# A change to a kernel

A Trainium2 kernel in raw Bass. Each change is traced through the code before it is run; then its result is given, and at the end why.

## The inputs

From the reference program:

~~~python
kernel_name = 'mk_gnn_resnorm_d1_gnn_r8_a9337d'
_drawn_inputs = setup_inputs
def setup_inputs(seed: int=0):
    np.random.seed(seed)
    _w = jnp.asarray
    def _rec_inputs():
        import jax
        import jax.numpy as jnp
        _gk = jax.random.key(seed)
        x = -0.000202 + 1 * jax.random.normal(jax.random.fold_in(_gk, 1), (12500, 64), jnp.float32)
        _s = jax.random.randint(jax.random.fold_in(_gk, 2), (100000,), 0, 12500, jnp.int32)
        _d = jax.random.randint(jax.random.fold_in(_gk, 3), (100000,), 0, 12500, jnp.int32)
        _loop = jnp.arange(12500, dtype=jnp.int32)
        src = jnp.concatenate([_s, _d, _loop])
        dst = jnp.concatenate([_d, _s, _loop])
        _o = jnp.argsort(dst, stable=True)
        src = src[_o]
        dst = dst[_o]
        edge_attr_16 = -5.3897e-05 + 0.999841 * jax.random.normal(jax.random.fold_in(_gk, 11), (212500, 16), jnp.float32)
        return (x, src, dst, edge_attr_16)
    x, src, dst, edge_attr_16 = _rec_inputs()
    def _L0_gnn_setup():
        import jax, jax.numpy as jnp
        import numpy as np
        N, E, D, ED, H, O = (12500, 200000, 64, 16, 64, 64)
        key = jax.random.key(seed)
        ks = jax.random.split(key, 8)
        fan_in = 2 * D + ED
        s = 1.0 / np.sqrt(fan_in)
        return {'x': jax.random.normal(ks[0], (N, D), dtype=jnp.float32), 'edge_attr': jax.random.normal(ks[1], (E, ED), dtype=jnp.float32), 'edge_index': jax.random.randint(ks[2], (2, E), 0, N, dtype=jnp.int32), 'W1': jax.random.normal(ks[3], (fan_in, H), dtype=jnp.float32) * s, 'b1': jnp.zeros((H,), dtype=jnp.float32), 'W2': jax.random.normal(ks[4], (2 * H + ED, H), dtype=jnp.float32) * s, 'b2': jnp.zeros((H,), dtype=jnp.float32), 'W3': jax.random.normal(ks[5], (2 * H + ED, O), dtype=jnp.float32) * s, 'b3': jnp.zeros((O,), dtype=jnp.float32)}
    _L0_gnn_all = _L0_gnn_setup()
    _L0_gnn_in = {k: v for k, v in _L0_gnn_all.items() if k in ('W1', 'b1', 'W2', 'b2', 'W3', 'b3')}
    del _L0_gnn_all
    return {'x': x, 'src': src, 'dst': dst, 'edge_attr_16': edge_attr_16, 'L0_gnn_W1': _L0_gnn_in['W1'], 'L0_gnn_b1': _L0_gnn_in['b1'], 'L0_gnn_W2': _L0_gnn_in['W2'], 'L0_gnn_b2': _L0_gnn_in['b2'], 'L0_gnn_W3': _L0_gnn_in['W3'], 'L0_gnn_b3': _L0_gnn_in['b3']}
def setup_inputs(seed=0):
    import zlib
    import numpy as np
    out = dict(_drawn_inputs(seed))
    spreads = {'L0_gnn_b1': (0.0, 0.1), 'L0_gnn_b2': (0.0, 0.577), 'L0_gnn_b3': (0.0, 0.8)}
    factors = {}
    for name, (base, spread) in spreads.items():
        noise = np.random.default_rng([zlib.crc32(name.encode()), seed]).standard_normal(out[name].shape)
        drawn = base * np.exp(spread * noise) if base else spread * noise
        out[name] = jnp.asarray(drawn.astype(out[name].dtype))
    for name, factor in factors.items():
        out[name] = (out[name] * factor).astype(out[name].dtype)
    return out
~~~

## The kernel

This version passes the check below. Parts that the changes do not touch are left out, as marked.

~~~python
import concourse.bass as bass
from concourse import mybir
from contextlib import ExitStack
def gnn_kernel(nc, x, src, dst, edge_attr, weights, out):
    fp32 = mybir.dt.float32
    bf16 = mybir.dt.bfloat16
    fp16 = mybir.dt.float16
    fp8 = mybir.dt.float8e4
    i32 = mybir.dt.int32
    u8 = mybir.dt.uint8
    ALU = mybir.AluOpType
    ACT = mybir.ActivationFunctionType
    X = mybir.AxisListType.X
    N, D = x.shape
    E, ED = edge_attr.shape
    P = nc.NUM_PARTITIONS
    LAYERS = len(weights)
    L = 125
    TILES = N // L
    T = 4
    B = T * L
    BATCHES = TILES // T
    W = 5
    CHUNKS = B // W
    ALL_CHUNKS = N // W
    KEYS = TILES * W
# ... lines 27 to 51 stand in the diff
    EPS = 1e-5
    DMA = 16
    LOWS = 5
    KEY_RING = 6
    RING = 4
    BUILD = 5
# ... lines 58 to 66 stand in the diff
    counts = nc.dram_tensor("counts", (BATCHES, L, WORDS), bf16).ap()
    parts_d = [nc.dram_tensor(f"parts_{n}", (N, PARTS * D), bf16).ap() for n in range(LAYERS)]
    attr_sums = nc.dram_tensor("attr_sums", (BATCHES, AROWS, B), fp32).ap()
    starts_d = nc.dram_tensor("starts", (ALL_CHUNKS,), fp32).ap()
    deg_d = nc.dram_tensor("deg", (N,), fp32).ap()
    slow_acc = nc.dram_tensor("slow_acc", (N, S), fp32).ap()
    ctx = ExitStack()
    with ctx:
        def sb(name, shape, dt=fp32):
            return ctx.enter_context(nc.sbuf_tensor(name, shape, dt))
        def sem(name):
            return ctx.enter_context(nc.semaphore(name))
# ... lines 79 to 87 stand in the diff
        lows = second.rearrange("p (b c) -> p b c", b=BATCHES)[:, :, 2 * CHUNKS:3 * CHUNKS]
        assert 3 * CHUNKS <= SLOT
        from_one = sb("from_one", [P, KEYS], fp16)
        ident = sb("ident", [P, P])
        is_key_flat = sb("is_key", [P, KEY_RING * (COLS + 1)], bf16)
# ... lines 93 to 106 stand in the diff
        acc_sb = acc_flat[:, :]
        own_sb = sb("own_sb", [OWN, 2, B])
        h_rows = sb("h_rows", [L, 2, T, D])
        node_rows = sb("node_rows", [L, 2, T, D])
        z = sb("z", [L, T, D])
        left = sb("left", [L, T, D])
        deg = sb("node_deg", [L, TILES])
        often = sb("often", [L, BATCHES])
# ... lines 115 to 131 left out
        at = TILES * D * 4
# ... lines 133 to 146 left out
        group_len = own_sb[0:1, 0, 0:GROUPS]
# ... lines 148 to 150 left out
        ps = ctx.enter_context(nc.psum_tensor("ps", [P, 8, BANK], fp32))
        build = ps[:, 0:BUILD, :]
        def acc_ps(g, at=slice(0, DENSE)):
            return ps[:, 5 if g < BATCHES or g % 2 else 0, at]
        turn_ps = ps[0:D, 6, 0:B]
        z_ps = ps[0:L, 6, 0:T * D].rearrange("p (t d) -> p t d", d=D)
        attr_ps = ps[D:OWN, 7, 0:B]
# ... lines 158 to 187 left out
        far_src_loaded = [sem(f"far_src_loaded{k}") for k in range(2)]
        far_landed = [sem(f"far_landed{k}") for k in range(2)]
        parts_stored = [sem(f"parts_stored{n}") for n in range(LAYERS)]
        attr_landed = [sem(f"attr_landed{s}") for s in range(RING)]
        masked = sem("masked")
        deg_kept = sem("deg_kept")
        rows_scaled = sem("rows_scaled")
        attr_split = sem("attr_split")
        attr_left = sem("attr_left")
        attr_summed = sem("attr_summed")
        far_summed = sem("far_summed")
# ... lines 199 to 212 left out
        h_loaded = [sem(f"h_loaded{k}") for k in range(2)]
# ... lines 214 to 217 left out
        conv_taken = sem("conv_taken")
        parts_ready = sem("parts_ready")
        nodes_ready = sem("nodes_ready")
        nodes_stored = [sem(f"nodes_stored{k}") for k in range(2)]
# ... lines 222 to 228 left out
        LAST = (LAYERS - 1) * BATCHES
        def slow_buf(at, width, dt=fp32, rows=P):
# ... lines 231 to 286 left out
        def slow_sp(sp):
            sp.wait_ge(slow_cleared, 1)
            for layer, (w, b) in enumerate(weights):
# ... lines 290 to 294 left out
                def turn(i, n, count):
# ... lines 296 to 306 left out
                with sp.Fori(0, TILES) as t:
# ... lines 308 to 314 left out
                    sp.dma_start(table[bass.ds(t * L, L), :], slow_out).then_inc(slow_stored, DMA)
            sp.wait_ge(slow_stored, (LAYERS * TILES + 1) * DMA)
        def slow_pool(pool):
            for layer in range(LAYERS):
                pool.wait_ge(slow_zeroed, (layer + 1) * DMA)
                def turn(i, n, count):
# ... lines 321 to 323 left out
                    nc.gpsimd.indirect_dma_start(
                        slow_rows[0:count, 0:D], None, feats[layer],
                        bass.IndirectOffsetOnAxis(ap=slow_src[0:count, 0:1], axis=0)).then_inc(slow_gathered[layer], DMA)
                    nc.gpsimd.indirect_dma_start(
                        slow_old[0:count, :], None, slow_acc,
                        bass.IndirectOffsetOnAxis(ap=slow_dst[0:count, 0:1], axis=0)).then_inc(slow_gathered[layer], DMA)
# ... lines 330 to 340 left out
        def slow_dve(dve):
# ... lines 342 to 344 left out
            for layer in range(LAYERS):
                def turn(i, n, count):
# ... lines 347 to 351 left out
                    nc.vector.tensor_scalar(slow_same[0:count, 0:count], slow_turn_ps[0:count, 0:count],
                                            slow_dst_f[0:count, 0:1], None, ALU.is_equal).then_inc(slow_same_ready, 1)
# ... lines 354 to 360 left out
                with dve.Fori(0, TILES) as t:
# ... lines 362 to 373 left out
                    else:
# ... lines 375 to 380 left out
                        nc.vector.tensor_reduce(var[:, 0:1], slow_sq, axis=X, op=ALU.add).then_inc(slow_var, 1)
                        dve.wait_ge(slow_std, t + 1)
                        ordered_step(nc.vector.reciprocal(rstd[:, 0:1], std[:, 0:1]), 7)
                        nc.vector.tensor_scalar(slow_out, slow_z, rstd[:, 0:1], None, ALU.mult).then_inc(slow_ready, 1)
        def slow_pe(pe):
            for layer in range(LAYERS):
                def turn(i, n, count):
# ... lines 388 to 405 left out
        def load_h(engine, g):
            layer, b = divmod(g, BATCHES)
            if g >= 2:
                engine.wait_ge(turned, g - 1)
            if layer:
                engine.wait_ge(nodes_stored[(g - BATCHES) % 2], ((g - BATCHES) // 2 + 1) * 2 * DMA)
            table = rows_d[layer - 1][b, :, :, :] if layer else x[b * B:(b + 1) * B, :].rearrange("(t p) d -> p t d", p=L)
            for r in range(2):
                rows = slice(ROWS[r], ROWS[r + 1])
                engine.dma_start(h_rows[rows, g % 2, :, :], table[rows, :, :]).then_inc(h_loaded[g % 2], DMA)
        def load_attr(engine, g):
            b = g % BATCHES
            engine.wait_ge(attr_stored[b % 2], (b // 2 + 1) * DMA)
            if g < BATCHES + 2:
                engine.wait_ge(attr_stored[g % 2], ((g - 2) // 2 + 1) * DMA)
            engine.wait_ge(conv_ready, g - 1)
            engine.dma_start(own_sb[D:OWN, g % 2, :], attr_sums[b, :, :]).then_inc(attr_loaded[g % 2], DMA)
        def load_x(engine, g):
            b = g - LAST
            if b >= 2:
                engine.wait_ge(nodes_ready, g - 1)
            table = x[b * B:(b + 1) * B, :].rearrange("(t p) d -> p t d", p=L)
            for r in range(2):
                rows = slice(ROWS[r], ROWS[r + 1])
                engine.dma_start(x_rows[rows, g % 2, :, :], table[rows, :, :]).then_inc(x_loaded[g % 2], DMA)
        def store_nodes(engine, g):
# ... lines 432 to 436 left out
            engine.wait_ge(nodes_ready, g + 1)
            for r in range(2):
                rows = slice(ROWS[r], ROWS[r + 1])
                engine.dma_start(table[rows, :, :], node_rows[rows, g % 2, :, :]).then_inc(nodes_stored[g % 2], DMA)
        def store_attr(engine, b):
            engine.wait_ge(attr_kept, b + 1)
            engine.dma_start(attr_sums[b, :, :], own_sb[D:OWN, b % 2, :]).then_inc(attr_stored[b % 2], DMA)
        def store_parts(engine, g):
            layer, b = divmod(g, BATCHES)
            engine.wait_ge(parts_ready, g + 1)
            table = parts_d[layer + 1][b * B:(b + 1) * B, :].rearrange("(t p) c -> p t c", p=L)
            for r in range(2):
                rows = slice(ROWS[r], ROWS[r + 1])
                engine.dma_start(table[rows, :, :],
# ... lines 451 to 461 stand in the diff
        @block.sync
        def _(sp):
            every = dst[0:STEPS * P].rearrange("(k e) -> e k", e=P)
            with nc.allow_non_contiguous_dma("every P-th target"):
                sp.dma_start(table[:, 0:STEPS], every[0:1, :]).then_inc(table_loaded, DMA)
                sp.dma_start(table[:, STEPS:STEPS + 1], dst[STEPS * P:STEPS * P + 1].rearrange("(a e) -> a e", a=1)
                             ).then_inc(table_loaded, DMA)
            sp.dma_start(x_stage, x.rearrange("(t p) d -> p t d", p=L)).then_inc(x_staged, DMA)
            for n, (w, b) in enumerate(weights):
# ... lines 471 to 474 left out
                for part in range(PARTS):
                    sp.dma_start(w_own[n][D + part * ED:D + (part + 1) * ED, :], w[2 * D:2 * D + ED, :]).then_inc(w_loaded, DMA)
            def load_block(g, q):
# ... lines 478 to 485 left out
                for r in range(2):
                    rows = slice(ROWS[r], ROWS[r + 1])
# ... lines 488 to 490 left out
                load_h(sp, g)
            sp.wait_ge(starts_ready, 1)
# ... lines 493 to 500 stand in the diff
            sp.dma_start(deg_rows, deg_d.rearrange("(t l) -> t l", l=L)).then_inc(deg_loaded, DMA)
            def load_group(n):
                s = n % RING
                if n >= RING:
# ... lines 505 to 522 stand in the diff
                rows = slice(ROWS[r], ROWS[r + 1])
                sp.dma_start(x_table[rows, :, :], parts[rows, 0, :, :, :].rearrange("p t a d -> p t (a d)")
# ... lines 525 to 528 left out
            for n in range(RING - 1):
                load_group(n)
            for g in range(BATCHES):
                for k in range(PER_BATCH):
                    n = g * PER_BATCH + k + RING - 1
# ... lines 534 to 544 stand in the diff
                            load_block(BATCHES, q)
                if g >= 1:
# ... lines 547 to 553 left out
            for k in range(2):
                sp.wait_ge(nodes_stored[k], (ALL + 1 - k) // 2 * 2 * DMA)
# ... lines 556 to 560 left out
        def _(pool):
# ... lines 562 to 572 left out
            for k in range(LISTS):
                nc.gpsimd.indirect_dma_start(
                    windows[:, k, :], None, one_by_one(dst),
                    bass.IndirectOffsetOnAxis(ap=base_ints[:, k:k + 1], axis=0)).then_inc(windows_landed, DMA)
            pool.wait_ge(starts_ready, 1)
            for edges, into, landed in ((dst, dst_w, dst_landed), (src, src_w, src_landed)):
                for k in range(LISTS):
# ... lines 580 to 660 stand in the diff
                slow_pool(pool)
        @block.scalar
        def _(act):
# ... lines 664 to 668 left out
            for n in range(2 * LISTS // T):
                act.wait_ge(keys_turned, n + 1)
                which, q = divmod(n, LISTS // T)
                into = (keys, lows)[which][:, q * in_bank:(q + 1) * in_bank, :]
# ... lines 673 to 675 left out
            def keep_counts(b, n):
                c = b * BUILDS + n
                if n == 0 and b >= 2:
                    act.wait_ge(counts_stored[b % 2], b // 2 * 2 * DMA)
                    act.wait_ge(applied, b - 1)
                    act.wait_ge(often_seen, b - 1)
                act.wait_ge(built, c + 1)
                nc.scalar.activation(blocks[0:L, b % 2, :, n * W:(n + 1) * W],
                                     build[0:L, c % BUILD, 0:COLS].rearrange("p (t w) -> p t w", w=W), ACT.Copy,
                                     saturate=True).then_inc(kept, 1)
            def store_counts(b):
                act.wait_ge(kept, (b + 1) * BUILDS)
                for r in range(2):
# ... lines 689 to 705 stand in the diff
                nc.scalar.copy(own_sb[0:D, g % 2, :], turn_ps).then_inc(h_kept, 1)
                if g + 2 < ALL:
                    load_h(act, g + 2)
                    load_attr(act, g + 2)
                if g >= LAST:
                    act.wait_ge(var_ready, g - LAST + 1)
# ... lines 712 to 717 stand in the diff
                    load_x(act, g + 2)
            act.wait_ge(bad_ready, 1)
            worse = act.value_load(bad[0:1, 0:1], min_val=0, max_val=1)
# ... lines 721 to 723 left out
        def _(dve):
            steps = [0]
            def ordered(ins):
                ins.then_inc(dve_step, 1)
                steps[0] += 1
                dve.wait_ge(dve_step, steps[0])
# ... lines 730 to 748 left out
            nc.vector.tensor_tensor(x_stage, x_stage, parts[0:L, 0, :, 0, :], ALU.subtract).then_inc(x_left, 1)
            dve.wait_ge(windows_landed, LISTS * DMA)
            for k in range(LISTS):
                last = nc.vector.tensor_scalar(valid[:, k, :], windows[:, k, :], first_node[:, k:k + 1], 0.0,
                                               ALU.is_lt, ALU.add, accum_out=fine[:, k:k + 1])
            ordered(last)
            ordered(nc.vector.tensor_tensor(starts, coarse, fine, ALU.add))
            nc.vector.tensor_scalar(start_ints[:, :], starts, float(E - P), None, ALU.min).then_inc(starts_ready, 1)
            dve.wait_ge(x_mid, 1)
            nc.vector.tensor_tensor(parts[0:L, 0, :, 2, :], x_stage, parts[0:L, 0, :, 1, :], ALU.subtract
# ... lines 759 to 765 stand in the diff
            dve.wait_ge(dst_landed, LISTS * DMA)
            ordered(nc.vector.tensor_tensor(
                rel, dst_w, first_node.rearrange("p (k a) -> p k a", a=1).to_broadcast([L, LISTS, P]), ALU.subtract))
            for r in range(W):
                ordered(nc.vector.tensor_scalar(valid, rel, float(r), None, ALU.is_equal))
                ordered(nc.vector.tensor_reduce(deg_chunk[:, :, r], valid, axis=X, op=ALU.add))
# ... lines 772 to 784 left out
            def make_low(b, n):
                m = (b * BUILDS + n) // LOWS
                if m >= 2:
                    dve.wait_ge(built, (m - 1) * LOWS)
                nc.vector.tensor_tensor(
# ... lines 790 to 792 left out
                    ALU.is_equal)
            def make_key(b, n):
                c = b * BUILDS + n
                if c >= KEY_RING:
                    dve.wait_ge(built, c - KEY_RING + 1)
                nc.vector.tensor_scalar(is_key[:, c % KEY_RING, 0:KEYS], from_one[:, :], keys[:, b, n:n + 1],
# ... lines 799 to 833 stand in the diff
            def keep_attr(b):
                dve.wait_ge(attr_summed, (b + 1) * PER_BATCH)
                if b >= 2:
                    dve.wait_ge(attr_stored[b % 2], b // 2 * DMA)
                nc.vector.tensor_copy(own_sb[D:OWN, b % 2, :], attr_ps).then_inc(attr_kept, 1)
            def keep_h(g):
                dve.wait_ge(turned, g + 1)
# ... lines 841 to 847 stand in the diff
                dve.wait_ge(conv_ready, g + 1)
                if g:
                    dve.wait_ge(*((parts_ready, g) if g <= LAST else (nodes_ready, g)))
                if 1 <= g <= LAST:
                    dve.wait_ge(nodes_ready, g)
                nc.vector.tensor_copy(z[:, :, :], z_ps).then_inc(conv_taken, 1)
                dve.wait_ge(conv_taken, g + 1)
                if layer < LAYERS - 1:
# ... lines 856 to 860 left out
                    nc.vector.tensor_tensor(to[2], left[:, :, :], to[1], ALU.subtract).then_inc(parts_ready, 1)
# ... lines 862 to 869 left out
                nc.vector.tensor_reduce(var[:, :], left[:, :, :], axis=X, op=ALU.add).then_inc(var_ready, 1)
                dve.wait_ge(std_ready, n + 1)
                ordered(nc.vector.reciprocal(rstd[:, :], std[:, :]))
                dve.wait_ge(nodes_stored[g % 2], g // 2 * 2 * DMA)
                nc.vector.tensor_tensor(node_rows[:, g % 2, :, :], z[:, :, :], per_node(rstd[:, :]), ALU.mult
                                        ).then_inc(nodes_ready, 1)
            def find_bad():
                dve.wait_ge(deg_kept, 1)
                nc.vector.tensor_reduce(flag_rows[:, 0:1], often[:, :], axis=X, op=ALU.max)
                nc.vector.tensor_reduce(flag_rows[:, 1:2], deg[:, :], axis=X, op=ALU.add).then_inc(flags_ready, 1)
# ... lines 880 to 883 left out
                ordered(nc.vector.tensor_reduce(flags[:, 3:4], flags[:, 0:3], axis=X, op=ALU.max))
                nc.vector.tensor_copy(bad[:, :], flags[:, 3:4]).then_inc(bad_ready, 1)
            for g in range(-1, BATCHES):
                for n in range(BUILDS):
                    if g + 1 < BATCHES:
# ... lines 889 to 898 stand in the diff
                        elif n == 11:
                            keep_h(g - 1)
                        elif n == 53:
# ... lines 902 to 904 left out
                    if g == 0 and n == 48:
                        dve.wait_ge(deg_turned, 1)
                        nc.vector.tensor_copy(deg[:, :], deg_ps).then_inc(deg_kept, 1)
# ... lines 908 to 922 left out
        def _(pe):
            pe.wait_ge(consts_ready, 4)
            pe.wait_ge(table_ready, 1)
            for q in range(4):
                last = nc.tensor.matmul(table_ps[:, q, :], ones_row[:, 0:L], table_f[:, q * TABLE_Q:(q + 1) * TABLE_Q],
                                        start=True, stop=True)
            last.then_inc(table_spread, 1)
            pe.wait_ge(keys_made, 1)
            for n in range(2 * LISTS // T):
# ... lines 932 to 934 left out
                for t in range(T):
                    last = nc.tensor.transpose(ps[:, n % 5, t * L:(t + 1) * L], (rel, low_of)[which][:, q * T + t, :],
                                               ident[0:L, 0:L])
                last.then_inc(keys_turned, 1)
            pe.wait_ge(w_loaded, (4 + PARTS) * LAYERS * DMA)
            def build_chunk(b, n):
# ... lines 941 to 946 left out
                nc.tensor.matmul(build[0:L, c % BUILD, 0:COLS], is_low[:, c // LOWS % 2, c % LOWS, :],
                                 is_key[:, c % KEY_RING, 0:COLS], start=True, stop=True).then_inc(built, 1)
            def apply_wide(g, t):
                layer, b = divmod(g, BATCHES)
                if t == 0:
                    if layer == 0:
                        pe.wait_ge(kept, (b + 1) * BUILDS)
# ... lines 954 to 961 left out
                if layer and t in QUARTERS:
                    pe.wait_ge(block_loaded[g % 2][QUARTERS.index(t)], loads_of(g) * 2 * DMA)
                nc.tensor.matmul(acc_ps(g), parts[0:L, layer % 2, t, 0:2, :].rearrange("p k d -> p (k d)"),
                                 blocks[0:L, g % 2, t, :], start=(t == 0), stop=False)
            def apply_narrow(g, tiles):
                layer = g // BATCHES
                for t in tiles:
                    side = t % 2 * D
                    last = nc.tensor.matmul(acc_ps(g)[side:side + D, :], parts[0:L, layer % 2, t, 2, :],
                                            blocks[0:L, g % 2, t, :], start=False, stop=(t >= TILES - 2))
                return last
            def sum_attr(b, k):
                group = b * PER_BATCH + k
                pe.wait_ge(masked, group + 1)
# ... lines 976 to 999 stand in the diff
                if g < BATCHES:
                    pe.wait_ge(rows_scaled, g + 1)
                if g:
                    pe.wait_ge(conv_taken, g)
                for t in range(T):
                    last = nc.tensor.transpose(turn_ps[:, t * L:(t + 1) * L], h_rows[:, g % 2, t, :], ident[0:L, 0:L])
                last.then_inc(turned, 1)
            def conv(g, tiles):
# ... lines 1008 to 1015 left out
                for t in tiles:
                    at = slice(t * L, (t + 1) * L)
                    nc.tensor.matmul(z_ps[:, t, :], acc_flat[:, at], w_src[layer][:, :], start=True, stop=False)
                    last = nc.tensor.matmul(z_ps[:, t, :], own_sb[:, g % 2, at], w_own[layer][:, :],
                                            start=False, stop=True)
# ... lines 1021 to 1032 stand in the diff
                            if u == 0 and i == 0 and ahead:
                                for first in range(4):
                                    build_chunk(g + 1, first)
# ... lines 1036 to 1047 stand in the diff
                    if g >= 1 and u == 0:
                        turn_h(g - 1)
                    if g >= 1 and 2 <= u < 2 + T:
                        conv(g - 1, [u - 2])
            for g in range(BATCHES, ALL):
                for q in range(4):
# ... lines 1054 to 1058 left out
                    last = apply_narrow(g, tiles)
                    last.then_inc(block_used[q], 1)
                    if g % BATCHES == 0:
                        if q == 0:
                            conv(g - 1, range(T))
                    elif g % BATCHES == 1:
# ... lines 1065 to 1072 stand in the diff
                        turn_h(g - 1)
                    elif q == 1:
                        conv(g - 1, [0, 1])
                    elif q == 2:
                        conv(g - 1, [2, 3])
# ... lines 1078 to 1085 stand in the diff
                    nc.tensor.matmul(flag_ps[:, L:L + 1], flag_rows[:, 1:2], ones[0:L, :], start=True, stop=True
                                     ).then_inc(flags_turned, 1)
# ... lines 1088 to 1111 left out
~~~

## The check

Each version is built for the chip and then run in the instruction-level simulator with its race detector on. The run must end, and the outputs must be finite and agree with the reference within bounds. A version can fail by a data race, a semaphore race, a deadlock, NaN or inf, wrong values, a read of memory that it has not written, or a refusal by the build. The simulator fills memory that was never written with NaN and refuses most reads of bytes that still belong to an earlier tile.

## Change 1, to the kernel above

~~~diff
--- before.py
+++ after.py
@@ -27,25 +27,29 @@
     COLS = KEYS + W
     LISTS = ALL_CHUNKS // L
     assert TILES * L == N and CHUNKS == TILES and LISTS * L == ALL_CHUNKS and BATCHES * T == TILES
-    GW = 50
-    FAR = 2
-    DENSE = B - FAR * GW
+    FAR = 125
+    DENSE = B - FAR
+    NEAR = 5
+    GW = DENSE // NEAR
     BUILDS = DENSE // W
-    BLOCK = (TILES + 1) * DENSE
+    COLUMNS = (TILES + 1) * DENSE
+    BLOCK = -(-COLUMNS // 4) * 4
     WORDS = TILES * DENSE // 2
-    PAUSES = [0, 5, 10]
+    PAUSES = [0, 6, 12]
     QUARTERS = [0, 24, 50, 74, TILES]
-    J = 8
+    J = 11
+    FJ = 18
     ROWS = [0, 112, L]
-    GROUPS = N // GW
-    PER_BATCH = B // GW
+    PER_BATCH = NEAR + 1
+    GROUPS = BATCHES * PER_BATCH
     GROUP_CHUNKS = GW // W
     GROUP = P * J
+    FAR_GROUP = P * FJ
     STEPS = E // P
     TABLE = -(-(STEPS + 1) // 4) * 4
     TABLE_Q = TABLE // 4
     BANK = 512
-    assert TABLE_Q <= BANK and COLS <= BANK and E % P and GROUPS % PER_BATCH == 0
+    assert TABLE_Q <= BANK and COLS <= BANK and E % P and NEAR * GROUP_CHUNKS * W == DENSE
     PARTS = 3
     EXACT = 87.0
     ROUND = 12582912.0
@@ -58,9 +62,11 @@
     AROWS = 3 * ED + 1
     OWN = D + AROWS
     UNIT = 10
-    STRETCH = TILES // PER_BATCH
-    BUILT = BUILDS // PER_BATCH
-    assert UNIT == STRETCH and BUILT * PER_BATCH == BUILDS and BUILDS % LOWS == 0
+    UNITS = TILES // UNIT
+    SUM_AFTER = [1, 3, 4, 6, 8, 9]
+    MASK_AT = [BUILDS * u // UNITS + 5 for u in SUM_AFTER]
+    GATHERS = [FJ * k // NEAR for k in range(NEAR + 1)]
+    assert BUILDS % LOWS == 0 and len(SUM_AFTER) == PER_BATCH and MASK_AT[-1] < BUILDS
     S = D + ED + 1
     rows_d = [nc.dram_tensor(f"rows_{n}", (BATCHES, L, T, D), fp32).ap() for n in range(1, LAYERS)]
     feats = [x] + [nc.dram_tensor(f"feats_{n}", (N, D), fp32).ap() for n in range(1, LAYERS)]
@@ -79,9 +85,9 @@
         parts_flat = sb("parts", [P, 2 * TILES * PARTS * D], bf16)
         parts = parts_flat[:, :].rearrange("p (k t a d) -> p k t a d", k=2, t=TILES, a=PARTS)
         blocks_flat = sb("blocks", [P, 2 * BLOCK], fp8)
-        blocks = blocks_flat[:, :].rearrange("p (k t s) -> p k t s", k=2, t=TILES + 1)
+        blocks = blocks_flat[:, :].rearrange("p (k c) -> p k c", k=2)[:, :, 0:COLUMNS].rearrange("p k (t s) -> p k t s", s=DENSE)
         block_words = blocks_flat[:, :].bitcast(bf16).rearrange("p (k c) -> p k c", k=2)
-        block_codes = blocks_flat[:, :].bitcast(u8).rearrange("p (k t s) -> p k t s", k=2, t=TILES + 1)
+        block_codes = blocks_flat[:, :].bitcast(u8).rearrange("p (k c) -> p k c", k=2)[:, :, TILES * DENSE:COLUMNS]
         SLOT = T * PARTS * D
         second = parts_flat[:, TILES * PARTS * D:2 * TILES * PARTS * D]
         keys = second.bitcast(fp32).rearrange("p (b c) -> p b c", b=BATCHES)[:, :, 0:CHUNKS]
@@ -93,14 +99,14 @@
         is_key = is_key_flat[:, :].rearrange("p (k c) -> p k c", k=KEY_RING)
         is_low = sb("is_low", [P, 2, LOWS, L], bf16)
         masks = sb("masks", [P, 2, J, GW], bf16)
-        attr_stage = sb("attr_stage", [P, RING, J * ED])
-        attr_parts = sb("attr_parts", [P, 2, J, AROWS + 1], bf16)
+        attr_stage = sb("attr_stage", [P, RING, FJ * ED])
+        attr_parts = sb("attr_parts", [P, 2, FJ, AROWS + 1], bf16)
         dst_stage = sb("dst_stage", [P, RING, J], i32)
         group_start = sb("group_start", [1, GROUPS], i32)
-        far_rows = sb("far_rows", [P, 2, FAR, J, PARTS * D], bf16)
-        far_masks = sb("far_masks", [P, 2, FAR, J, GW], bf16)
-        far_src = sb("far_src", [P, BATCHES, FAR, J], i32)
-        far_dst = sb("far_dst", [P, BATCHES, FAR, J], i32)
+        far_rows = sb("far_rows", [P, 2, FJ, PARTS * D], bf16)
+        far_masks = sb("far_masks", [P, 2, FJ, FAR], fp8)
+        far_src = sb("far_src", [P, BATCHES, FJ], i32)
+        far_dst = sb("far_dst", [P, BATCHES, FJ], i32)
         w_src = [sb(f"w_src{n}", [2 * D, D]) for n in range(LAYERS)]
         w_own = [sb(f"w_own{n}", [OWN, D]) for n in range(LAYERS)]
         acc_flat = sb("acc_sb", [P, B])
@@ -451,11 +457,10 @@
                                  parts[rows, (layer + 1) % 2, b * T:(b + 1) * T, :, :].rearrange("p t a d -> p t (a d)")
                                  ).then_inc(parts_stored[layer + 1], DMA)
         def start_of(engine, n):
-            return engine.value_load(group_start[0:1, n:n + 1], min_val=0, max_val=E - GROUP)
-        def far_group(g, h):
-            if g < BATCHES:
-                return g * PER_BATCH + PER_BATCH - FAR + h
-            return GROUPS + (g - BATCHES) * FAR + h
+            size = GROUP if n % PER_BATCH < NEAR else FAR_GROUP
+            return engine.value_load(group_start[0:1, n:n + 1], min_val=0, max_val=E - size)
+        def far_group(g):
+            return g * PER_BATCH + NEAR if g < BATCHES else GROUPS + g - BATCHES
         def loads_of(g):
             return (g - BATCHES) // 2 + 1
         block = ctx.enter_context(nc.Block())
@@ -493,8 +498,9 @@
             with nc.allow_non_contiguous_dma("starts of the chunks"):
                 sp.dma_start(starts_d.rearrange("(k p) -> p k", p=L), starts).then_inc(starts_stored, DMA)
                 sp.wait_ge(starts_stored, DMA)
-                sp.dma_start(start_row[:, 0:GROUPS],
-                             starts_d.rearrange("(g t) -> t g", t=GROUP_CHUNKS)[0:1, :]).then_inc(start_row_loaded, DMA)
+                sp.dma_start(start_row[:, 0:GROUPS].rearrange("a (b k) -> a b k", k=PER_BATCH),
+                             starts_d.rearrange("(a b c) -> a b c", a=1, c=CHUNKS)[:, :, 0:BUILDS + 1:GROUP_CHUNKS]
+                             ).then_inc(start_row_loaded, DMA)
                 sp.wait_ge(deg_ready, 1)
                 sp.dma_start(deg_d.rearrange("(k p r) -> p k r", p=L, r=W), deg_chunk).then_inc(deg_stored, DMA)
             sp.wait_ge(deg_stored, DMA)
@@ -505,18 +511,17 @@
                     sp.wait_ge(attr_split, (n - RING + 1) * PARTS)
                     sp.wait_ge(masked, n - RING + 1)
                 start = start_of(sp, n)
-                sp.dma_start(attr_stage[:, s, :], edge_attr[bass.ds(start, GROUP), :].rearrange("(p j) c -> p (j c)", j=J)
+                b, k = divmod(n, PER_BATCH)
+                size, js = (GROUP, J) if k < NEAR else (FAR_GROUP, FJ)
+                sp.dma_start(attr_stage[:, s, 0:js * ED], edge_attr[bass.ds(start, size), :].rearrange("(p j) c -> p (j c)", j=js)
                              ).then_inc(attr_landed[s], DMA)
-                b, k = divmod(n, PER_BATCH)
-                h = k - (PER_BATCH - FAR)
-                into = dst_stage[:, s, :] if h < 0 else far_dst[:, b, h, :]
-                sp.dma_start(into, dst[bass.ds(start, GROUP)].rearrange("(p j) -> p j", j=J)
+                into = dst_stage[:, s, :] if k < NEAR else far_dst[:, b, :]
+                sp.dma_start(into, dst[bass.ds(start, size)].rearrange("(p j) -> p j", j=js)
                              ).then_inc(attr_landed[s], DMA)
             def load_far(b):
-                for h in range(FAR):
-                    start = start_of(sp, b * PER_BATCH + PER_BATCH - FAR + h)
-                    sp.dma_start(far_src[:, b, h, :], src[bass.ds(start, GROUP)].rearrange("(p j) -> p j", j=J)
-                                 ).then_inc(far_src_loaded[b % 2], DMA)
+                start = start_of(sp, b * PER_BATCH + NEAR)
+                sp.dma_start(far_src[:, b, :], src[bass.ds(start, FAR_GROUP)].rearrange("(p j) -> p j", j=FJ)
+                             ).then_inc(far_src_loaded[b % 2], DMA)
             sp.wait_ge(x_split, 1)
             x_table = parts_d[0].rearrange("(t p) c -> p t c", p=L)
             for r in range(2):
@@ -534,11 +539,10 @@
                     if n < GROUPS:
                         load_group(n)
                     if g >= 1:
-                        if k == 1:
+                        if k == 0:
                             store_attr(sp, g - 1)
-                        elif k == 2 and g + 1 < BATCHES:
+                        elif k == 1 and g + 1 < BATCHES:
                             load_h(sp, g + 1)
-                        elif k == 3 and g + 1 < BATCHES:
                             load_far(g + 1)
                     if k == PER_BATCH - RING and g == BATCHES - 1:
                         for q in range(4):
@@ -580,81 +584,56 @@
                     nc.gpsimd.indirect_dma_start(
                         into[:, k, :], None, one_by_one(edges),
                         bass.IndirectOffsetOnAxis(ap=start_ints[:, k:k + 1], axis=0)).then_inc(landed, DMA)
-            def gather_rows(g, h, j):
+            def gather_rows(g, j):
                 layer = g // BATCHES
-                if h == 0 and j == 0:
+                if j == 0:
                     if layer == 0:
-                        pool.wait_ge(far_src_loaded[g % 2], (g // 2 + 1) * FAR * DMA)
+                        pool.wait_ge(far_src_loaded[g % 2], (g // 2 + 1) * DMA)
                     if g % BATCHES <= 1:
                         pool.wait_ge(parts_stored[layer], (2 * BATCHES if layer else 2) * DMA)
-                if j == 0 and g >= 2:
-                    pool.wait_ge(far_summed, (g - 2) * FAR + h + 1)
+                    if g >= 2:
+                        pool.wait_ge(far_summed, g - 1)
                 nc.gpsimd.indirect_dma_start(
-                    far_rows[:, g % 2, h, j, :], None, parts_d[layer],
-                    bass.IndirectOffsetOnAxis(ap=far_src[:, g % BATCHES, h, j:j + 1], axis=0)).then_inc(far_landed[g % 2], DMA)
+                    far_rows[:, g % 2, j, :], None, parts_d[layer],
+                    bass.IndirectOffsetOnAxis(ap=far_src[:, g % BATCHES, j:j + 1], axis=0)).then_inc(far_landed[g % 2], DMA)
             rests = [0]
             def rest():
                 for k in range(2):
-                    nc.gpsimd.tensor_scalar(attr_stage[:, 2:4, :], attr_stage[:, 0:2, :], 1.0, None, ALU.mult
+                    nc.gpsimd.tensor_scalar(attr_stage[:, 2, 0:256], attr_stage[:, 0, 0:256], 1.0, None, ALU.mult
                                             ).then_inc(rested, 1)
                     rests[0] += 1
                     pool.wait_ge(rested, rests[0])
             def gather_batch(g):
-                for i in range(FAR * J):
-                    if i in PAUSES:
+                for j in range(FJ):
+                    if j in PAUSES:
                         rest()
-                    gather_rows(g, i // J, i % J)
+                    gather_rows(g, j)
             def split_attr(n):
                 s, turn = n % RING, n % 2
                 pool.wait_ge(attr_landed[s], (n // RING + 1) * 2 * DMA)
                 if n >= 2:
                     pool.wait_ge(attr_summed, n - 1)
-                values = attr_stage[:, s, :].rearrange("p (j c) -> p j c", c=ED)
-                nc.gpsimd.tensor_copy(attr_parts[:, turn, :, 0:ED], values).then_inc(attr_split, 1)
+                js = J if n % PER_BATCH < NEAR else FJ
+                values = attr_stage[:, s, 0:js * ED].rearrange("p (j c) -> p j c", c=ED)
+                into = [attr_parts[:, turn, 0:js, part * ED:(part + 1) * ED] for part in range(PARTS)]
+                nc.gpsimd.tensor_copy(into[0], values).then_inc(attr_split, 1)
                 pool.wait_ge(attr_split, n * PARTS + 1)
-                nc.gpsimd.tensor_tensor(values, values, attr_parts[:, turn, :, 0:ED], ALU.subtract
-                                        ).then_inc(attr_left, 1)
+                nc.gpsimd.tensor_tensor(values, values, into[0], ALU.subtract).then_inc(attr_left, 1)
                 pool.wait_ge(attr_left, n + 1)
-                nc.gpsimd.tensor_copy(attr_parts[:, turn, :, ED:2 * ED], values).then_inc(attr_split, 1)
+                nc.gpsimd.tensor_copy(into[1], values).then_inc(attr_split, 1)
                 pool.wait_ge(attr_split, n * PARTS + 2)
-                nc.gpsimd.tensor_tensor(attr_parts[:, turn, :, 2 * ED:3 * ED], values, attr_parts[:, turn, :, ED:2 * ED], ALU.subtract
-                                        ).then_inc(attr_split, 1)
-            def make_rows(g):
-                pool.wait_ge(conv_taken, g + 1)
-                if g >= 2:
-                    pool.wait_ge(nodes_stored[g % 2], g // 2 * 2 * DMA)
-                for t in range(T):
-                    n = g % BATCHES * T + t
-                    last = nc.gpsimd.tensor_scalar(node_rows[:, g % 2, t, :], z[:, t, :], 0.0, deg[:, n:n + 1],
-                                                   ALU.max, ALU.mult)
-                last.then_inc(nodes_ready, 1)
-            def scale_rows(b):
-                pool.wait_ge(h_loaded[b % 2], (b // 2 + 1) * 2 * DMA)
-                if b == 0:
-                    pool.wait_ge(deg_kept, 1)
-                for t in range(T):
-                    n = b * T + t
-                    last = nc.gpsimd.tensor_scalar(h_rows[:, b % 2, t, :], h_rows[:, b % 2, t, :], deg[:, n:n + 1], None,
-                                                   ALU.mult)
-                last.then_inc(rows_scaled, 1)
+                nc.gpsimd.tensor_tensor(into[2], values, into[1], ALU.subtract).then_inc(attr_split, 1)
             for g in range(BATCHES):
                 for k in range(PER_BATCH):
                     split_attr(g * PER_BATCH + k)
-                    if k < PER_BATCH - FAR:
-                        for i in range(k * FAR * J // (PER_BATCH - FAR), (k + 1) * FAR * J // (PER_BATCH - FAR)):
-                            gather_rows(g, i // J, i % J)
-                    if k == 7 and g:
-                        make_rows(g - 1)
-                    if k == 8:
-                        scale_rows(g)
+                    if k < NEAR:
+                        for j in range(GATHERS[k], GATHERS[k + 1]):
+                            gather_rows(g, j)
             for g in range(BATCHES, ALL):
                 if g % BATCHES == 0:
-                    make_rows(g - 1)
                     gather_batch(g)
                 if (g + 1) % BATCHES:
                     gather_batch(g + 1)
-                if g % BATCHES and g <= LAST:
-                    make_rows(g - 1)
             pool.wait_ge(bad_ready, 1)
             worse = pool.value_load(bad[0:1, 0:1], min_val=0, max_val=1)
             with pool.If(worse > 0):
@@ -689,17 +668,40 @@
                     rows = slice(ROWS[r], ROWS[r + 1])
                     act.dma_start(counts[b, rows, :], block_words[rows, b % 2, 0:WORDS]
                                  ).then_inc(counts_stored[b % 2], DMA)
-            for b in range(BATCHES):
+            def scale_rows(b):
+                act.wait_ge(h_loaded[b % 2], (b // 2 + 1) * 2 * DMA)
+                if b == 0:
+                    act.wait_ge(deg_kept, 1)
+                for t in range(T):
+                    n = b * T + t
+                    last = nc.scalar.mul(h_rows[:, b % 2, t, :], h_rows[:, b % 2, t, :], deg[:, n:n + 1])
+                last.then_inc(rows_scaled, 1)
+            def make_rows(g):
+                act.wait_ge(conv_taken, g + 1)
+                if g >= 2:
+                    act.wait_ge(nodes_stored[g % 2], g // 2 * 2 * DMA)
+                for t in range(T):
+                    n = g % BATCHES * T + t
+                    last = nc.scalar.activation(node_rows[:, g % 2, t, :], z[:, t, :], ACT.Relu, scale=deg[:, n:n + 1])
+                last.then_inc(nodes_ready, 1)
+            for g in range(-1, BATCHES):
                 for n in range(BUILDS):
-                    keep_counts(b, n)
-                store_counts(b)
+                    if g + 1 < BATCHES:
+                        keep_counts(g + 1, n)
+                    if g >= 0 and n == 54:
+                        scale_rows(g)
+                    if g >= 1 and n == 60:
+                        make_rows(g - 1)
+                if g + 1 < BATCHES:
+                    store_counts(g + 1)
             store_attr(act, BATCHES - 1)
+            make_rows(BATCHES - 1)
             store_parts(act, BATCHES - 1)
             store_nodes(act, BATCHES - 1)
             load_h(act, BATCHES + 1)
             load_attr(act, BATCHES + 1)
             for g in range(BATCHES, ALL):
-                act.wait_ge(far_summed, (g + 1) * FAR)
+                act.wait_ge(far_summed, g + 1)
                 act.wait_ge(conv_ready, g)
                 nc.scalar.copy(acc_sb, acc_ps(g, slice(0, B))).then_inc(acc_kept, 1)
                 act.wait_ge(turned, g + 1)
@@ -712,6 +714,7 @@
                     nc.scalar.activation(std[:, :], var[:, :], ACT.Sqrt, bias=eps[0:L, 0:1],
                                          scale=1.0 / D).then_inc(std_ready, 1)
                 if g < LAST:
+                    make_rows(g)
                     store_parts(act, g)
                 store_nodes(act, g)
                 if LAST <= g + 2 < ALL:
@@ -759,7 +762,11 @@
                                     ).then_inc(x_split, 1)
             dve.wait_ge(start_row_loaded, DMA)
             ordered(nc.vector.tensor_tensor(group_len, start_row[:, 1:GROUPS + 1], start_row[:, 0:GROUPS], ALU.subtract))
+            far_len = group_len.rearrange("a (b k) -> a b k", k=PER_BATCH)[:, :, NEAR:PER_BATCH]
+            far_start = start_row[:, 0:GROUPS].rearrange("a (b k) -> a b k", k=PER_BATCH)[:, :, NEAR:PER_BATCH]
+            ordered(nc.vector.tensor_scalar(far_len, far_len, float(GROUP - FAR_GROUP), None, ALU.add))
             ordered(nc.vector.tensor_reduce(flags[:, 2:3], group_len, axis=X, op=ALU.max))
+            ordered(nc.vector.tensor_scalar(far_start, far_start, float(E - FAR_GROUP), None, ALU.min))
             nc.vector.tensor_scalar(group_start[:, :], start_row[:, 0:GROUPS], float(E - GROUP), None, ALU.min
                                     ).then_inc(group_start_ready, 1)
             nc.vector.tensor_scalar(flags[:, 2:3], flags[:, 2:3], float(GROUP) + 0.5, None, ALU.is_ge)
@@ -799,35 +806,30 @@
                                         None, ALU.is_equal).then_inc(keyed, 1)
             def make_mask(b, k):
                 n = b * PER_BATCH + k
-                h = k - (PER_BATCH - FAR)
+                if n >= 2:
+                    dve.wait_ge(attr_summed, n - 1)
                 dve.wait_ge(attr_landed[n % RING], (n // RING + 1) * 2 * DMA)
-                if h < 0:
-                    if n >= 2:
-                        dve.wait_ge(attr_summed, n - 1)
-                    into = masks[:, n % 2, :, :]
-                    targets = dst_stage[:, n % RING, :]
-                else:
-                    if b >= 2:
-                        dve.wait_ge(far_summed, (b - 2) * FAR + h + 1)
-                    into = far_masks[:, b % 2, h, :, :]
-                    targets = far_dst[:, b, h, :]
                 nc.vector.scalar_tensor_tensor(
-                    out=into,
-                    in0=targets.rearrange("p (j a) -> p j a", a=1).to_broadcast([P, J, GW]),
-                    scalar=float(n * GW - 1),
+                    out=masks[:, n % 2, :, :],
+                    in0=dst_stage[:, n % RING, :].rearrange("p (j a) -> p j a", a=1).to_broadcast([P, J, GW]),
+                    scalar=float(b * B + k * GW - 1),
                     in1=from_one[:, 0:GW].rearrange("p (a n) -> p a n", a=1).to_broadcast([P, J, GW]),
                     op0=ALU.subtract, op1=ALU.is_equal).then_inc(masked, 1)
             def make_far_masks(g):
-                for h in range(FAR):
-                    dve.wait_ge(far_summed, (g - 2) * FAR + h + 1)
-                    nc.vector.scalar_tensor_tensor(
-                        out=far_masks[:, g % 2, h, :, :],
-                        in0=far_dst[:, g % BATCHES, h, :].rearrange("p (j a) -> p j a", a=1).to_broadcast([P, J, GW]),
-                        scalar=float((g % BATCHES * PER_BATCH + PER_BATCH - FAR + h) * GW - 1),
-                        in1=from_one[:, 0:GW].rearrange("p (a n) -> p a n", a=1).to_broadcast([P, J, GW]),
-                        op0=ALU.subtract, op1=ALU.is_equal).then_inc(masked, 1)
+                b = g % BATCHES
+                if g < BATCHES:
+                    n = g * PER_BATCH + NEAR
+                    dve.wait_ge(attr_landed[n % RING], (n // RING + 1) * 2 * DMA)
+                if g >= 2:
+                    dve.wait_ge(far_summed, g - 1)
+                nc.vector.scalar_tensor_tensor(
+                    out=far_masks[:, g % 2, :, :],
+                    in0=far_dst[:, b, :].rearrange("p (j a) -> p j a", a=1).to_broadcast([P, FJ, FAR]),
+                    scalar=float(b * B + DENSE - 1),
+                    in1=from_one[:, 0:FAR].rearrange("p (a n) -> p a n", a=1).to_broadcast([P, FJ, FAR]),
+                    op0=ALU.subtract, op1=ALU.is_equal, saturate=False).then_inc(masked, 1)
             def keep_acc(g):
-                dve.wait_ge(far_summed, (g + 1) * FAR)
+                dve.wait_ge(far_summed, g + 1)
                 if g:
                     dve.wait_ge(conv_ready, g)
                 nc.vector.tensor_copy(acc_sb, acc_ps(g, slice(0, B))).then_inc(acc_kept, 1)
@@ -841,7 +843,7 @@
                 nc.vector.tensor_copy(own_sb[0:D, g % 2, :], turn_ps).then_inc(h_kept, 1)
             def look(b):
                 dve.wait_ge(kept, (b + 1) * BUILDS)
-                nc.vector.tensor_reduce(often[:, b:b + 1], block_codes[0:L, b % 2, TILES, :], axis=X, op=ALU.max
+                nc.vector.tensor_reduce(often[:, b:b + 1], block_codes[0:L, b % 2, :], axis=X, op=ALU.max
                                         ).then_inc(often_seen, 1)
             def make_nodes(g):
                 layer, b = divmod(g, BATCHES)
@@ -889,10 +891,12 @@
                         if n % LOWS == 0:
                             make_low(g + 1, n)
                         make_key(g + 1, n)
-                    if g >= 0 and n % BUILT == 5:
-                        make_mask(g, n // BUILT)
+                    if g >= 0 and n in MASK_AT[0:NEAR]:
+                        make_mask(g, MASK_AT.index(n))
+                    if g >= 0 and n == MASK_AT[NEAR]:
+                        make_far_masks(g)
                     if g >= 1:
-                        if n == 1:
+                        if n == 4:
                             keep_acc(g - 1)
                         elif n == 6:
                             keep_attr(g - 1)
@@ -976,24 +980,24 @@
                 pe.wait_ge(attr_split, (group + 1) * PARTS)
                 if k == 0 and b:
                     pe.wait_ge(attr_kept, b)
-                h = k - (PER_BATCH - FAR)
-                mask = masks[:, group % 2, :, :] if h < 0 else far_masks[:, b % 2, h, :, :]
-                for j in range(J):
-                    last = nc.tensor.matmul(attr_ps[:, k * GW:(k + 1) * GW],
-                                            attr_parts[:, group % 2, j, 0:AROWS], mask[:, j, :],
-                                            start=(j == 0), stop=(j == J - 1))
+                js = J if k < NEAR else FJ
+                at = slice(k * GW, (k + 1) * GW) if k < NEAR else slice(DENSE, B)
+                mask = masks[:, group % 2, :, :] if k < NEAR else far_masks[:, b % 2, :, :]
+                for j in range(js):
+                    last = nc.tensor.matmul(attr_ps[:, at], attr_parts[:, group % 2, j, 0:AROWS], mask[:, j, :],
+                                            start=(j == 0), stop=(j == js - 1))
                 last.then_inc(attr_summed, 1)
-            def sum_far(g, h):
-                at = slice(DENSE + h * GW, DENSE + (h + 1) * GW)
-                pe.wait_ge(masked, far_group(g, h) + 1)
-                pe.wait_ge(far_landed[g % 2], (g // 2 + 1) * FAR * J * DMA)
-                for j in range(J):
-                    nc.tensor.matmul(acc_ps(g, at), far_rows[:, g % 2, h, j, 0:2 * D], far_masks[:, g % 2, h, j, :],
+            def sum_far(g):
+                at = slice(DENSE, B)
+                pe.wait_ge(masked, far_group(g) + 1)
+                pe.wait_ge(far_landed[g % 2], (g // 2 + 1) * FJ * DMA)
+                for j in range(FJ):
+                    nc.tensor.matmul(acc_ps(g, at), far_rows[:, g % 2, j, 0:2 * D], far_masks[:, g % 2, j, :],
                                      start=(j == 0), stop=False)
-                for j in range(J):
+                for j in range(FJ):
                     side = j % 2 * D
-                    last = nc.tensor.matmul(acc_ps(g, at)[side:side + D, :], far_rows[:, g % 2, h, j, 2 * D:3 * D],
-                                            far_masks[:, g % 2, h, j, :], start=False, stop=(j >= J - 2))
+                    last = nc.tensor.matmul(acc_ps(g, at)[side:side + D, :], far_rows[:, g % 2, j, 2 * D:3 * D],
+                                            far_masks[:, g % 2, j, :], start=False, stop=(j >= FJ - 2))
                 last.then_inc(far_summed, 1)
             def turn_h(g):
                 pe.wait_ge(h_loaded[g % 2], (g // 2 + 1) * 2 * DMA)
@@ -1021,12 +1025,13 @@
                 if tiles[-1] == T - 1:
                     last.then_inc(conv_ready, 1)
             for g in range(-1, BATCHES):
-                for u in range(PER_BATCH):
+                for u in range(UNITS):
                     unit = range(u * UNIT, (u + 1) * UNIT)
                     for i in range(UNIT):
                         ahead = 1 <= g < BATCHES - 1
                         if g + 1 < BATCHES:
-                            for n in range(u * BUILT + i * BUILT // UNIT, u * BUILT + (i + 1) * BUILT // UNIT):
+                            t = u * UNIT + i
+                            for n in range(t * BUILDS // TILES, (t + 1) * BUILDS // TILES):
                                 if not (ahead and n < 4):
                                     build_chunk(g + 1, n)
                         if g >= 0:
@@ -1036,12 +1041,12 @@
                             apply_wide(g, u * UNIT + i)
                     if g >= 0:
                         last = apply_narrow(g, unit)
-                        if u == PER_BATCH - 1:
+                        if u == UNITS - 1:
                             last.then_inc(applied, 1)
-                        sum_attr(g, u)
-                        if u == PER_BATCH - 1:
-                            for h in range(FAR):
-                                sum_far(g, h)
+                        if u in SUM_AFTER:
+                            sum_attr(g, SUM_AFTER.index(u))
+                        if u == UNITS - 1:
+                            sum_far(g)
                     if g == 0 and u == 5:
                         pe.wait_ge(deg_loaded, DMA)
                         nc.tensor.transpose(deg_ps, deg_rows, ident[0:TILES, 0:TILES]).then_inc(deg_turned, 1)
@@ -1065,8 +1070,7 @@
                         if q == 0:
                             turn_h(g - 1)
                         elif q == 1:
-                            for h in range(FAR):
-                                sum_far(g - 1, h)
+                            sum_far(g - 1)
                         elif q == 2:
                             conv(g - 1, [0, 1])
                     elif q == 0:
@@ -1078,8 +1082,7 @@
                 if g % BATCHES == 1:
                     conv(g - 1, [2, 3])
                 if g % BATCHES:
-                    for h in range(FAR):
-                        sum_far(g, h)
+                    sum_far(g)
                 if g == BATCHES:
                     pe.wait_ge(flags_ready, 1)
                     nc.tensor.transpose(flag_ps[:, 0:L], flag_rows[:, 0:1], ident[0:L, 0:L])
~~~

### Trace

1. Inventory, in diff order.
- Constants: FAR 125 columns, DENSE 375, GW 75, BUILDS 75, PER_BATCH 6, GROUPS 150, J 11, FJ 18, GROUP 1408, FAR_GROUP 2304, BLOCK 37876. SUM_AFTER, MASK_AT and GATHERS are new.
- `blocks`, `block_codes`: padded halves.
- `masks`, `attr_stage`, `attr_parts`, `far_*`: resized; `far_masks` becomes fp8.
- `start_of`, `far_group`, `start_row` load, `load_group`, `load_far`, and the places of `store_attr`, `load_h`.
- Pool: `gather_rows`, `rest`, `split_attr`; `make_rows` and `scale_rows` leave.
- ACT: gains those two; its loop runs from -1.
- DVE: length flags, `make_mask`, `make_far_masks`, `keep_acc` at n 4.
- PE: build rate, `sum_attr`, `sum_far`; banks 0, 5 and 7.

2. Views. COLUMNS = 101*375 = 37875, padded to 37876, so each half starts at a multiple of 4 and the bf16 view divides. `keep_counts` writes 101 x 5 columns per chunk, n up to 74, ending at column 375. `block_codes` is the last 375 columns, the same bytes. Quarter edges times 375 are 9000, 18750, 27750 and 37500, all even. These agree.

3. Group starts. `[:, :, 0:BUILDS + 1:GROUP_CHUNKS]` is 0:76:15, giving 0, 15, ..., 75: six per batch, matching `k=PER_BATCH`. `far_len` has 896 taken off, so far lengths up to 2304 pass the 1408.5 test. Is `far_start` clamped before the lengths are taken? No: `group_len` is formed first through `ordered`. Batch 24's far start is clamped to E - 2304, and the masks discard foreign targets. Expected sizes are about 1275 and 2125, with spreads near 35 and 45, so the fallback is unlikely.

4. SP loads. At g, k the group is 6g+k+3; the last, 149, comes at g=24, k=2, just before `load_block`. `load_far(g+1)` at k=1 follows waits for `attr_split` of group 6g; Pool got there only after waiting for `far_src_loaded` of batch g-1, so two loads on one parity cannot mix. `store_attr(g-1)` needs DVE n=6 of batch g, and `load_h(g+1)` needs `turned` g from PE u=0. Neither depends on a later SP load: group 6g+3 is issued before the first wait and 6g+4 before the second.

5. DVE against PE. MASK_AT is 12, 27, 35, 50, 65, 72. PE has built 15, 30, 37, 52, 67 and 75 chunks when it sums after u = 1, 3, 4, 6, 8, 9. Each mask precedes the key PE has already needed, or follows it by fewer than the six ring slots. For `keep_acc` at n=4, key 4 of batch g+1 requires `built` only up to the previous batch's end, while PE builds four ahead. No cycle appears in the printed waits.

6. ACT's added work. `scale_rows(0)` at n=54 waits for `deg_kept`, made at DVE n=48; chunk 54 cannot be built until DVE passed there. `make_rows(g-1)` at n=60 waits for `conv_taken` g; conv ends at u=5, and DVE's n=53 needs only chunk 47. In the later layers, `make_rows(g)` precedes `store_parts(g)`, which needed the same conv anyway. The Relu with scale `deg` equals max times `deg` because degrees are positive. The removed Pool waits (`h_loaded`, `deg_kept`, `conv_taken`, `nodes_stored`) all reappear on ACT.

7. PSUM and masks. In bank 7, `sum_attr` closes each group before the next opens. In `sum_far`, `start=(j == 0)` clears bits in the accumulator bank after `apply_narrow` has finished. The Trainium skill's PSUM page says data stays and only bits go, so columns 0:375 survive. `far_masks[g % 2]` is rewritten after `far_summed >= g - 1`; matmuls complete in order, so the earlier `sum_attr` readers are done too. The fp8 moving operand beside bf16 weights has the same form as `blocks` in `apply_wide`.

8. Space. The printed tensors total about 211024 bytes: parts 76800, blocks 75752, far_rows 13824, is_key 6072, attr_stage 4608, far_masks 4500, own_sb 4000, attr_parts 3600, masks 3300, both far lists 3600, and the rest about 14968. The usable figure is about 212992, so 1968 remain for allocations in left-out lines. This stays open; the net growth is 4096.

9. Who writes what `rest` reads? It is `attr_stage[:, 2, 0:256] = attr_stage[:, 0, 0:256] * 1.0`. `load_group` writes `attr_stage[:, s, 0:js * ED]` with s = n % 4: 11*16 = 176 columns for a near group, 288 for a far one. `split_attr` writes back over the same js*ED columns.

10. Does slot 0 ever receive a far group? Far groups are n = 6b+5: 5, 11, 17, 23, ..., 149, always odd. Modulo 4 they give 1, 3, 1, 3, ..., 1. Slot 0 holds n = 0, 4, 8, ..., 148, with k = 0, 4, 2, ..., always near. So only columns 0:176 of slot 0 are written by any printed line, and 176:256 never are. Before the change, every load filled all 128 columns of a slot, so the old `rest` read written data.

11. Is `rest` reached? `gather_batch(BATCHES)` runs at g=25 with j=0 in PAUSES, unconditionally, on every schedule. `attr_stage` is its own `sb` allocation. No printed line clears it; a memset in the left-out lines would save the read, but none is shown. The result lands in slot 2, which nothing later consumes, so outputs would not turn NaN; the read itself is the fault.

12. Weighing. Ordering, counts and masks hold up where printed; space is tight but undecided. The certain fault is the Pool read of `attr_stage[:, 0, 176:256]`, never written, at the first pause after the first layer. The forecast is a failure by a read of unwritten memory, with a build refusal over space the lesser possibility.

Verdict before the run: it reads memory that it has not written, or goes out of bounds (chance of passing: 12 in 100).

### Result

The version read memory that it had not written, or went out of bounds.

~~~text
RuntimeError: Attempt to read data for sbuf tensor attr_stage (id: 13) accessed memory that's partially uninitialized
~~~

## Trying a fix

Steps 9 to 11 found this fault: `attr_stage` is read in `rest`, and slot 0 holds only near groups, so "partially uninitialized" fits its columns 176:256. Slot 1 takes far groups such as 5 and 149, 288 columns each, so reading it supplies all 256 columns with the pause's length kept.

~~~diff
--- before.py
+++ after.py
@@ -600,5 +600,5 @@
             def rest():
                 for k in range(2):
-                    nc.gpsimd.tensor_scalar(attr_stage[:, 2, 0:256], attr_stage[:, 0, 0:256], 1.0, None, ALU.mult
+                    nc.gpsimd.tensor_scalar(attr_stage[:, 2, 0:256], attr_stage[:, 1, 0:256], 1.0, None, ALU.mult
                                             ).then_inc(rested, 1)
                     rests[0] += 1
~~~

Group 149 is the last in slot 1. Pool waits for its load and for `attr_left` at 150 before the first `rest`, so the new read is written and ordered. Slot 2's last split is covered by the `attr_summed` waits of later groups. No count or allocation changes. The remaining risk is a fault in the later layers, which the stop may have hidden, such as the order of `make_rows` on ACT; the printed waits show no cycle there. Chance of passing: 80 in 100.

The patched version passed the check.

The run confirms that, with slot 1 as the source, the pauses read only written bytes and that the later layers, which the stop had hidden, end with outputs in bounds; the patched version was not run on a chip. The patch cures the unwritten read. It adds no wait and gives up no overlap and no part of the change.

## Why change 1 failed

The rule that decides the case is that a version can fail by a read of memory that it has not written, as this Pool read is; it comes from the stated check and the message. Before the change, one width protected these lines: every load filled all 128 columns of its slot, so any slot would do as the source of `rest`. On a chip the stale bytes would only be scaled into slot 2, which no printed line reads afterwards, so only the checker objects (not run).

The trace in hindsight. The forecast was right. Steps 9 and 10 decided it, and they hold; step 11, that the pause is reached unconditionally, holds too. Step 11 left open a clearing memset in unprinted lines; the message rules out one that covers all of the bytes read. Step 8 left 1968 bytes for unprinted allocations; the build accepted the kernel, and the patched version, whose tensors are the same, passes, so space is not a fault. The orderings checked in steps 4 to 7 and the starts in step 3 stand unchanged in the patched version. Steps 5 and 6 leaned partly on left-out lines, for instance what stands at `n == 53`.

To carry over. When a change makes loads into a ring of slots vary in width, work out which slots ever receive the wide load, and check every fixed-width read of the ring, filler instructions included, against the columns that slot actually gets.
